# Graph attention layer with normalised input, ELU and residual addition

A Trainium2 kernel in raw Bass, and a series of changes to it. Each change is traced through the code, then its result is given.

A first phase normalises and projects the rows of `x` into a `table` in DRAM. Meanwhile the sync queue loads halves of adjacency rows into rotating buffers, `pack` on the scalar engine turns them into bytes, and vector `max` and `match_replace` steps pick out the edges. `attend_edges` then works unit by unit: `front` computes gather columns, table rows are gathered, `score_edges` and `weigh` form and apply the attention weights, and the tensor engine sums rows in PSUM. `normalise`, `grow` and `finish` divide by the softmax sum and apply ELU, and `x` is added by accumulating DMAs before or during the output store. Counting semaphores order every engine and DMA, with small rings such as three `facts` slots and four `result` slots.

## The inputs

The reference program's inputs, by name, type and shape:

~~~text
x: float32 [6144, 512]
adj: int32 [6144, 6144]
L0_gnn_W: float32 [8, 512, 64]
L0_gnn_a1: float32 [8, 64]
L0_gnn_a2: float32 [8, 64]
~~~

## The kernel

This version passes the check below. Parts that the changes do not touch are left out, as marked.

~~~python
import concourse.bass as bass
from concourse import mybir
from contextlib import ExitStack
F32 = mybir.dt.float32
BF16 = mybir.dt.bfloat16
I32 = mybir.dt.int32
ALU = mybir.AluOpType
ACT = mybir.ActivationFunctionType
AX = mybir.AxisListType
P = 128
N = 6144
D = 512
H = 8
F = 64
HF = H * F
TILES = N // P
KC = D // P
TABLE = HF + H
EPS = 1e-5
ALPHA = 0.2
NEG_BIG = -9e15
FLAG_SPREAD = 60.0
STEP = 1 << 14
INFO = 2 + 2 * H
GROUP = 1024
GROUPS = N // GROUP
XB = 6
EARLY = 30
HALF = N // 2
COPY_TILES, COPY_ROWS = 2, 8
COPIED = tuple(range(0, 22, COPY_TILES)) + (46,)
PACK = 4
def cuts(shares, inside=(), narrowest=8):
    marks = {0, N} | set(range(0, N, 512)) | set(inside)
    marks |= {narrowest * round(N * (k / shares) ** 2 / narrowest) for k in range(1, shares)}
    marks = sorted(marks)
    kept = [0]
    for m in marks[1:]:
        if m - kept[-1] >= narrowest:
            kept.append(m)
    return list(zip(kept[:-1], kept[1:]))
def even_shares(shares):
    marks = [max(8 * PACK * (k > 0), N * k * k // (shares * shares)) for k in range(shares + 1)]
    return list(zip(marks[:-1], marks[1:]))
class Visit:
    def __init__(self, tile, lo, hi, segments, slots, blocks, kind, place, first, last):
        self.tile, self.lo, self.hi, self.slots = tile, lo, hi, slots
        self.direct, self.rest = blocks
        self.segments = [s for s in segments if lo <= s[0] < hi]
        self.kind, self.place, self.first, self.last = kind, place, first, last
def edge_blocks(tile):
    for start, blocks in ((38, (2, 1)), (32, (1, 2)), (22, (3, 1)), (16, (2, 2)), (12, (3, 2)), (10, (2, 3)), (8, (4, 2)),
                          (7, (3, 3)), (5, (5, 2)), (4, (5, 3)), (3, (6, 3)), (2, (6, 4))):
        if tile >= start:
            return blocks
# ... lines 56 to 71 left out
VISITS = make_visits()
V = len(VISITS)
SLOTS = {"A": 40, "B": 24, "C": 16}
COUNT = {"A": 8, "B": 12, "C": 36}
FIRST = {"A": 0, "B": 8, "C": 20}
SEGMENTS = max(len(v.segments) for v in VISITS)
LAYOUTS = {1: even_shares(16), 2: even_shares(8), 12: even_shares(4)}
DIRECT = max(v.direct for v in VISITS)
WIDEST = 10
EARLY_VISITS = next(k for k, v in enumerate(VISITS) if v.tile >= EARLY)
EARLY_KINDS = (("A", 0, 8), ("B", 8, 20), ("C", 20, EARLY_VISITS))
# ... lines 83 to 104 left out
UNITS = make_units()
U = len(UNITS)
GROUPED = [u for u in UNITS if u.last]
BLOCKS = max(u.blocks for u in UNITS)
RESTS = max(u.rests for u in UNITS)
# ... lines 110 to 116 left out
def broadcast_rows(ap, rows=P):
    return bass.AP(tensor=ap.tensor, offset=ap.offset, ap=[[0, rows]] + list(ap.ap))
def S1(sb):
    return sb["s12"][:, 0]
def S2(sb):
    return sb["s12"][:, 1]
def layout_of(t):
    return max(k for k in LAYOUTS if k <= t)
def segments_of(t):
    return [(lo // PACK, hi // PACK) for lo, hi in LAYOUTS[layout_of(t)]]
def buffer_of(i):
    return i % 6 if i < 2 * EARLY else (i - 2 * EARLY) % 3
def occupant(i):
    return max((k for k in range(i) if buffer_of(k) == buffer_of(i)), default=None)
def adj_landed(i):
    return 16 * sum(buffer_of(k) == buffer_of(i) for k in range(i + 1))
def steps_of(t):
    return sum(2 * (v.slots // 8) - 1 for v in VISITS if v.tile == t)
def cut_count(t):
    return sum(steps_of(s) for s in range(1, t))
def copy_nodes(queue, sb, x, out, t):
    rows = slice(t * P, (t + COPY_TILES) * P)
    queue.dma_start(out[rows].rearrange("(p r) d -> p (r d)", r=COPY_ROWS),
                    x[rows].rearrange("(p r) d -> p (r d)", r=COPY_ROWS)).then_inc(sb["copied"], 16)
def lies_in_output(unit):
    return all(t - t % COPY_TILES in COPIED for t in range(unit.tile, unit.tile + unit.tiles))
def load_adj(sp, sb, adj, i):
    u, t = buffer_of(i), i // 2
    if occupant(i) is not None:
        sp.wait_ge(sb["checked"], occupant(i) + 1)
        if occupant(i) < 2:
            sp.wait_ge(sb["keyed"], 1)
    sp.dma_start(sb["adj_rows"][u][:], adj[t * P:(t + 1) * P, i % 2 * HALF:(i % 2 + 1) * HALF]).then_inc(sb["adj_loaded"][u], 16)
def pack(nc, act, sb, t, half):
    i = 2 * t + half
    act.wait_ge(sb["adj_loaded"][buffer_of(i)], adj_landed(i))
    if t >= 3:
        act.wait_ge(sb["searched"], t - 2)
    if i:
        act.wait_ge(sb["checked"], i)
    words = sb["packed"][:, t % 2, half * HALF // PACK:(half + 1) * HALF // PACK]
    nc.scalar.activation(words.bitcast(mybir.dt.uint8), sb["adj_rows"][buffer_of(i)][:], ACT.Square, bias=sb["eight"][:], scale=-17.0,
                         accum_out=sb["sums"][:, t, half:half + 1]).then_inc(sb["checked"], 1)
def greatest(nc, dve, sb, t, n):
    lo, hi = segments_of(t)[n]
    dve.wait_ge(sb["checked"], 2 * t + 1 if hi <= HALF // PACK else 2 * t + 2)
    if n == 0 and t >= 3:
        dve.wait_ge(sb["cands_ready"], t - 2)
    ins = nc.vector.max(sb["best"][:, t % 2, 8 * n:8 * n + 8], sb["packed"][:, t % 2, lo:hi])
    if n == len(segments_of(t)) - 1:
        ins.then_inc(sb["best_found"], 1)
def search(nc, dve, sb, t, n):
    lo, hi = segments_of(t)[n]
# ... lines 170 to 173 left out
    if n == len(segments_of(t)) - 1:
        ins.then_inc(sb["searched"], 1)
def rank(nc, dve, sb, t, n):
    cut = cut_count(t)
    for v in (v for v in VISITS if v.tile == t):
# ... lines 179 to 189 left out
        if n % 2 == 0:
            nc.vector.max(best, part).then_inc(sb["cut_step"], 1)
        else:
            nc.vector.match_replace(part, best, part, 0.0).then_inc(sb["cut_step"], 1)
        return
def shares_of(t):
    visits = [v for v in VISITS if v.tile == t]
    return [(v, [lo for lo, _ in LAYOUTS[layout_of(t)]].index(v.lo), len(v.segments)) for v in visits]
def by_byte(array, first, segments):
    return array[:, 8 * PACK * first:8 * PACK * (first + segments)].rearrange("p (b w) -> p b w", b=PACK)
def rise(nc, dve, sb, t):
# ... lines 201 to 203 left out
    for v, first, segments in shares_of(t):
        places = sb["places"][:, t % 2, 8 * first:8 * (first + segments)].unsqueeze(1).to_broadcast([P, PACK, 8 * segments])
        ins = nc.vector.scalar_tensor_tensor(by_byte(sb["risen"], first, segments), places, float(PACK),
                                             by_byte(sb["bases"][layout_of(t)], first, segments), ALU.mult, ALU.add)
    ins.then_inc(sb["rose"], 1)
def candidates(nc, dve, sb, t):
    dve.wait_ge(sb["rose"], t)
    if t >= 3:
        dve.wait_ge(sb["cut_step"], cut_count(t - 1))
    for v, first, segments in shares_of(t):
        found = sb["best"][:, t % 2, 8 * first:8 * (first + segments)].bitcast(mybir.dt.uint8).rearrange("p (w b) -> p b w", b=PACK)
        ins = nc.vector.scalar_tensor_tensor(by_byte(sb["cands"][:, t % 2], first, segments), found, 81.0,
                                             by_byte(sb["risen"], first, segments), ALU.is_equal, ALU.mult)
    ins.then_inc(sb["cands_ready"], 1)
def scan_step(nc, dve, sb, t, n, first):
    segments = len(segments_of(t))
    if n < segments:
# ... lines 221 to 231 left out
def rank_last(nc, dve, sb, t):
    rise(nc, dve, sb, t)
    candidates(nc, dve, sb, t)
    for n in range(steps_of(t)):
        rank(nc, dve, sb, t, n)
# ... lines 237 to 242 left out
def scan_cost(t, n):
    segments = segments_of(t)
    lo, hi = segments[n % len(segments)]
    return 0.3 + 0.00107 * (hi - lo)
def setup(nc, sb, x, adj, W, a1, a2):
    with ExitStack() as ctx:
        a_rows = ctx.enter_context(nc.sbuf_tensor("a_rows", [P, 2, H, F], F32))
        product = ctx.enter_context(nc.sbuf_tensor("product", [P, 2, 2, H, F], F32))
        w_loaded, a_loaded, ones_set = (ctx.enter_context(nc.semaphore(n)) for n in ("w_loaded", "a_loaded", "ones_set"))
        product_done, folded = (ctx.enter_context(nc.semaphore(n)) for n in ("product_done", "folded"))
# ... lines 253 to 283 left out
        def _(dve):
            def fold(kc):
                dve.wait_ge(product_done, kc + 1)
                nc.vector.tensor_reduce(sb["Wa"][:, kc, :], product[:, kc % 2].rearrange("p a h f -> p (a h) f"),
                                        AX.X, ALU.add).then_inc(folded, 1)
            dve.wait_ge(a_loaded, 32)
            for kc in range(KC):
                dve.wait_ge(w_loaded, 16 * KC)
                if kc >= 2:
                    dve.wait_ge(folded, kc - 1)
                nc.vector.tensor_tensor(product[:, kc % 2], sb["W"][:, kc, :].rearrange("p (h f) -> p h f", h=H)
                                        .unsqueeze(1).to_broadcast([P, 2, H, F]), a_rows[:], ALU.mult).then_inc(product_done, 1)
# ... lines 296 to 298 left out
def count_early(nc, dve, sb, crowd_done, shares, filled, counted):
    E, n = EARLY_VISITS, [0]
    used = {kind: sb["used" + kind] for kind, _, _ in EARLY_KINDS}
    degree, listed, empty, rising, in_slots, in_rows = (sb[name] for name in ("degree", "listed", "empty", "rising_col", "in_slots", "in_rows"))
    def did(ins):
        n[0] += 1
        ins.then_inc(counted, 1)
    def settle():
        dve.wait_ge(counted, n[0])
    dve.wait_ge(crowd_done, shares)
    dve.wait_ge(sb["cut_step"], cut_count(EARLY))
    dve.wait_ge(sb["checked"], 2 * EARLY)
    for kind, v0, v1 in EARLY_KINDS:
        did(nc.vector.tensor_scalar(used[kind][:], sb["info" + kind][:, 0:v1 - v0, 0:SLOTS[kind]], 0.0, None, ALU.is_gt))
# ... lines 313 to 334 left out
def project_and_scan(nc, sb, x, adj, table, out):
    x_rows, x_loaded = sb["x_rows"], sb["x_loaded"]
    HB = 3
# ... lines 338 to 350 left out
    with ExitStack() as ctx:
        def buf(name, shape, dtype=F32):
            return ctx.enter_context(nc.sbuf_tensor(name, shape, dtype))
        def psum(name, shape):
            return ctx.enter_context(nc.psum_tensor(name, shape, F32))
        def sem(name):
            return ctx.enter_context(nc.semaphore(name))
# ... lines 358 to 394 left out
            def moments(t):
                if t < TILES:
                    dve.wait_ge(x_loaded[t % XB], 16 * (t // XB + 1))
                    nc.vector.bn_stats(stats[:, t], x_rows[:, t % XB]).then_inc(stats_done, 1)
            def scale(t):
                if t < TILES:
                    dve.wait_ge(std_done, t + 1)
                    nc.vector.reciprocal(rstd[:, t:t + 1], std[:, t:t + 1]).then_inc(rstd_done, 1)
# ... lines 403 to 413 left out
            def longest(n):
                which, j, lo, hi = searches[n]
                dve.wait_ge(sb["keyed"], 1)
                nc.vector.max(crowd[:, which % 2, 8 * j:8 * j + 8], keys[:, lo:hi]).then_inc(segments_done, 1)
# ... lines 418 to 460 left out
            def deviation(t):
                if t < TILES:
                    act.wait_ge(squares_done, t + 1)
                    nc.scalar.activation(std[:, t:t + 1], squares[:, t:t + 1], ACT.Sqrt, bias=eps[:], scale=1.0 / D).then_inc(std_done, 1)
# ... lines 465 to 503 left out
            def turn(t):
                if t < TILES:
                    pe.wait_ge(norm_done, t + 1)
                    if t >= 2:
                        pe.wait_ge(normedT_done, t - 1)
                    for kc in range(KC):
                        mm = nc.tensor.transpose(psT[:, t % 2, kc], normed[:, t % 2, kc * P:(kc + 1) * P], sb["ident"][:])
                    mm.then_inc(transposed, 1)
# ... lines 512 to 525 left out
        def _(pool):
# ... lines 527 to 532 left out
            for v0, v1 in runs(0, V, lambda v: v.direct):
                ins = nc.gpsimd.memset(sb["taken"][:, v0:v1], float(VISITS[v0].direct))
            ins.then_inc(filled, 1)
            pool.wait_ge(consts_set, 4)
            def spread(t):
                if t >= TILES:
                    return
                pool.wait_ge(stats_done, t + 1)
                nc.gpsimd.tensor_tensor(both[:, t], stats[:, t, 0:3], stats[:, t, 3:6], ALU.add).then_inc(moment_step, 1)
                nc.gpsimd.tensor_tensor(gap[:, t, 0:1], stats[:, t, 4:5], stats[:, t, 1:2], ALU.subtract).then_inc(moment_step, 1)
                pool.wait_ge(moment_step, 4 * t + 2)
# ... lines 544 to 546 left out
                pool.wait_ge(moment_step, 4 * t + 4)
                nc.gpsimd.tensor_tensor(squares[:, t:t + 1], both[:, t, 2:3], gap[:, t, 2:3], ALU.add).then_inc(squares_done, 1)
            def offset(t):
                if t >= TILES:
# ... lines 551 to 555 left out
            def add_up(t):
                pool.wait_ge(h_copied, t + 1)
                if t >= 1:
                    pool.wait_ge(added, t)
                nc.gpsimd.tensor_tensor(sb["node_sum"][:], sb["node_sum"][:], h_rows[:, t % HB, 0:HF], ALU.add).then_inc(added, 1)
            for t in range(3):
                spread(t)
# ... lines 563 to 570 left out
def plan(nc, sb, table):
    E, kinds = EARLY_VISITS, EARLY_KINDS
    with ExitStack() as ctx:
        def buf(name, shape, dtype=F32):
            return ctx.enter_context(nc.sbuf_tensor(name, shape, dtype))
        def sem(name):
            return ctx.enter_context(nc.semaphore(name))
# ... lines 578 to 582 left out
        psA = ctx.enter_context(nc.psum_tensor("psA", [P, 512], F32))
        psB = ctx.enter_context(nc.psum_tensor("psB", [P, 512], F32))
        psC = ctx.enter_context(nc.psum_tensor("psC2", [P, 512], F32))
        psD = ctx.enter_context(nc.psum_tensor("psD2", [P, 512], F32))
# ... lines 587 to 591 left out
        def _(pool):
            nc.gpsimd.memset(mean_row[:, 1], 0.0)
            nc.gpsimd.affine_select(out=sb["earlier"][:], in_=sb["ones"][:], compare_op=ALU.is_gt, fill=0.0,
                                    base=0, pattern=[[1, P]], channel_multiplier=-1).then_inc(made, 1)
            nc.gpsimd.iota(sb["row_no"][:], [[0, 1]], base=1, channel_multiplier=1, allow_small_or_imprecise_dtypes=True).then_inc(made, 1)
        @block.vector
        def _(dve):
            n = [0]
            def did(ins):
                n[0] += 1
                ins.then_inc(step, 1)
            def settle():
                dve.wait_ge(step, n[0])
# ... lines 605 to 660 left out
        def _(pe):
# ... lines 662 to 668 left out
            nc.tensor.matmul(psD[:, 0:2 * H], sb["ones"][0:H, :], ext[:], start=True, stop=True).then_inc(summed, 1)
            nc.tensor.matmul(psC[:, 0:HF], sb["ones"][:], sb["node_sum"][:], start=True, stop=True).then_inc(summed, 1)
        @block.sync
        def _(sp):
            sp.wait_ge(mean_ready, 1)
            sp.dma_start(table[N + 1:N + 2], mean_row[:, 0]).then_inc(stored, 16)
            sp.dma_start(table[0:1], mean_row[:, 1]).then_inc(stored, 16)
            sp.wait_ge(stored, 32)
def attend_edges(nc, sb, x, adj, table, out):
    AHEAD, TURNS, RING, LOW = 3, 4, 36, HF // 2
    late = next(u for u, w in enumerate(UNITS) if w.tile >= EARLY)
    COUNTED = late - 6
# ... lines 681 to 686 left out
    E = next(k for k, v in enumerate(VISITS) if v.tile >= EARLY)
# ... lines 688 to 698 left out
    with ExitStack() as ctx:
        def buf(name, shape, dtype=F32):
            return ctx.enter_context(nc.sbuf_tensor(name, shape, dtype))
        def psum(name, shape):
            return ctx.enter_context(nc.psum_tensor(name, shape, F32))
        def sem(name):
            return ctx.enter_context(nc.semaphore(name))
# ... lines 706 to 712 left out
        column = buf("list_column", [P, AHEAD, RESTS], mybir.dt.uint32)
        nodes = buf("nodes", [P, RING, TABLE])
        to_row = buf("to_row", [P, TURNS, RESTS, P])
        score = buf("score", [P, 3, BLOCKS, H])
        recip, agg = buf("recip", [P, 2, H]), buf("agg", [P, 2, 2, HF])
        result = buf("result", [P, 4, 2, HF])
        used, degree, half, listed, empty = (buf(n, [P, LV] + more) for n, more in (
            ("late_used", [SLOTS["C"]]), ("late_degree", []), ("late_half", []), ("late_listed", []), ("late_empty", [])))
        rising, late_sums, worst, flag_f = buf("late_rising", [P, LV, DIRECT]), buf("late_sums", [P, LV]), buf("worst", [P, 1]), buf("flag_f", [1, 1])
        psC, psP = psum("psC", [P, 512]), psum("psP", [P, 2, 3, 512])
        psW = psum("psW", [P, 64, H])
        gathered = [sem(f"gathered{u}") for u in range(AHEAD)]
        x_added, stored, laid = ([sem(f"{n}{u}") for u in range(4)] for n in ("x_added", "out_stored", "out_added"))
# ... lines 726 to 729 left out
        turned, weights, weighted, summed = sem("turned"), sem("weights"), sem("weighted"), sem("rows_summed")
        weights_kept = sem("weights_kept")
        below_done, agg_done, grown_done = sem("below_done"), sem("agg_done"), sem("grown_done")
        recips, bent = sem("recips"), sem("bent")
        late_step, late_counted, late_placed, late_planned = sem("late_step"), sem("late_counted"), sem("late_placed"), sem("late_planned")
        worst_ready, worst_summed, late_cleared = sem("worst_ready"), sem("worst_summed"), sem("late_cleared")
        block = ctx.enter_context(nc.Block())
        xt = x.rearrange("(t p) d -> p t d", p=P)
        ot = out.rearrange("(t p) d -> p t d", p=P)
        def out_written(g):
            return 16 * sum(lies_in_output(v) == lies_in_output(GROUPED[g]) for v in GROUPED[g % 4:g + 1:4])
        owned = [sum(w.n for w in UNITS[:u]) for u in range(U + 1)]
        def landed(u):
            return 16 * sum(w.blocks for w in UNITS[u % AHEAD:u + 1:AHEAD])
        def looked(array, w, more=INFO):
            width = w.slots + more
            return array[:, 0:w.rests * width].rearrange("p (q c) -> p q c", c=width)
        def by_head(ap):
            return ap.rearrange("p q (h f) -> p q h f", h=H)
        def by_half(ap):
            return ap.rearrange("p a (h f) -> p a h f", f=F)
        def by_part(ap, w):
            return ap.rearrange("p (a k) h -> p a k h", a=w.n)
        def group_of(g):
            w = GROUPED[g]
            return w, UNITS.index(w)
        @block.gpsimd
        def _(pool):
            nc.gpsimd.iota(edge_no[:], [[1, longest * P]], base=0, channel_multiplier=0, allow_small_or_imprecise_dtypes=True).then_inc(made, 1)
            nc.gpsimd.iota(list_no[:], [[P, longest]], base=0, channel_multiplier=1, allow_small_or_imprecise_dtypes=True).then_inc(made, 1)
            nc.gpsimd.memset(rising[:], 0.0).then_inc(late_cleared, 1)
            def add_x(g):
                w, o = GROUPED[g], g % 4
                pool.wait_ge(bent, g + 1)
                if lies_in_output(w):
                    if g == 0:
                        pool.wait_ge(sb["copied"], 16 * len(COPIED))
                    nc.gpsimd.dma_start(ot[:, w.tile:w.tile + w.tiles], result[:, o, 0:w.tiles], accum_op=ALU.add).then_inc(laid[o], 16)
                else:
                    nc.gpsimd.dma_start(result[:, o, 0:w.tiles], xt[:, w.tile:w.tile + w.tiles], accum_op=ALU.add).then_inc(x_added[o], 16)
            for u, w in enumerate(UNITS):
                k = u % AHEAD
# ... lines 772 to 791 left out
        @block.sync
        def _(sp):
            for u in range(U):
                for i in range(2 * EARLY + 3, 2 * TILES):
                    if max(0, act_round[i - 3 - 2 * EARLY]) == u:
                        load_adj(sp, sb, adj, i)
            for k in range(4):
                sp.wait_ge(stored[k], 16 * sum(not lies_in_output(w) for w in GROUPED[k::4]))
                sp.wait_ge(laid[k], 16 * sum(lies_in_output(w) for w in GROUPED[k::4]))
        @block.scalar
        def _(act):
            def square(u):
                if u >= U:
# ... lines 805 to 810 left out
                for i, v in enumerate(w.parts):
                    nc.scalar.activation(owner[:, u % 2, i * w.rest * P:(i + 1) * w.rest * P], edge_no[:, 0:w.rest * P], ACT.Square,
                                         bias=sb["neg_centre"][:, v:v + 1]).then_inc(squared, 1)
            def facts_out(u):
                if u >= U:
# ... lines 816 to 825 left out
            def grow(g):
                w, o = GROUPED[g], g % 4
                act.wait_ge(agg_done, g + 1)
                if g >= 4:
                    act.wait_ge(laid[o] if lies_in_output(GROUPED[g - 4]) else stored[o], out_written(g - 4))
                nc.scalar.activation(result[:, o, 0:w.tiles], agg[:, g % 2, 0:w.tiles], ACT.Relu, scale=-1.0).then_inc(below_done, 1)
                act.wait_ge(below_done, g + 1)
                nc.scalar.activation(result[:, o, 0:w.tiles], result[:, o, 0:w.tiles], ACT.Exp, scale=-1.0).then_inc(grown_done, 1)
            def store(u):
                if u < 0 or not UNITS[u].last or lies_in_output(UNITS[u]):
                    return
                g, w = UNITS[u].group, UNITS[u]
                act.wait_ge(x_added[g % 4], out_written(g))
                act.dma_start(ot[:, w.tile:w.tile + w.tiles], result[:, g % 4, 0:w.tiles]).then_inc(stored[g % 4], 16)
            act.wait_ge(made, 1)
            square(0)
# ... lines 842 to 850 left out
            for u, w in enumerate(UNITS):
                due = [item for item, r in zip(act_items, act_round) if r == u]
                act.wait_ge(shifted, u + 1)
                nc.scalar.activation(psW[:, 0:w.blocks], score[:, 2, 0:w.blocks], ACT.Exp).then_inc(weights, 1)
                nc.scalar.activation(nodes[:, node_at[u]:node_at[u] + w.blocks, HF:TABLE], score[:, 2, 0:w.blocks], ACT.Exp).then_inc(weights_kept, 1)
                facts_out(u + 3)
                square(u + 4)
# ... lines 858 to 868 left out
        def _(dve):
            dve.wait_ge(made, 2)
            def own(u):
                if u >= U:
                    return
                w = UNITS[u]
                for i, v in enumerate(w.parts):
                    span = slice(i * w.rest * P, (i + 1) * w.rest * P)
                    dve.wait_ge(squared, owned[u] + i + 1)
                    nc.vector.tensor_scalar(owner[:, u % 2, span], owner[:, u % 2, span], sb["half_sq"][:, v:v + 1],
                                            None, ALU.is_lt).then_inc(owners, 1)
            def front(u):
                if u >= U:
                    return
                w = UNITS[u]
                s, q = w.slots, w.rests
                rows = looked(facts[:, u % AHEAD], w, 2)
                pick = chosen[:, 0:q * s].rearrange("p (q s) -> p q s", s=s)
                dve.wait_ge(facts_done, u + 1)
                nc.vector.tensor_tensor(slot[:, 0:q].rearrange("p (a r) -> p a r", a=w.n),
                                        list_no[:, 0:w.rest].unsqueeze(1).to_broadcast([P, w.n, w.rest]),
                                        rows[:, :, s].rearrange("p (a r) -> p a r", a=w.n), ALU.subtract).then_inc(front_step, 1)
                dve.wait_ge(front_step, 3 * u + 1)
                nc.vector.tensor_tensor(pick, edge_no[:, 0:s].unsqueeze(1).to_broadcast([P, q, s]),
                                        slot[:, 0:q].unsqueeze(2).to_broadcast([P, q, s]), ALU.is_equal).then_inc(front_step, 1)
                dve.wait_ge(front_step, 3 * u + 2)
                nc.vector.tensor_tensor(pick, pick, rows[:, :, 0:s], ALU.mult).then_inc(front_step, 1)
                dve.wait_ge(front_step, 3 * u + 3)
                if u >= AHEAD:
                    dve.wait_ge(gathered[u % AHEAD], landed(u - AHEAD))
                with nc.allow_low_precision(reason="whole numbers, of which one at most is not zero"):
                    nc.vector.tensor_reduce(column[:, u % AHEAD, 0:q], pick, AX.X, ALU.add).then_inc(columns, 1)
            def turn(u):
                if u >= U:
                    return
                w = UNITS[u]
                q, s = w.rests, w.slots
                if u >= TURNS:
                    dve.wait_ge(summed, u - TURNS + 1)
                dve.wait_ge(facts_done, u + 1)
                nc.vector.tensor_tensor(to_row[:, u % TURNS, 0:q], edge_no[:, 1:P + 1].unsqueeze(1).to_broadcast([P, q, P]),
                                        looked(facts[:, u % AHEAD], w, 2)[:, :, s + 1:s + 2].to_broadcast([P, q, P]),
                                        ALU.is_equal).then_inc(turned, 1)
            def score_edges(u):
                w = UNITS[u]
                k, b, n0 = u % AHEAD, w.blocks, node_at[u]
                dve.wait_ge(gathered[k], landed(u))
                dve.wait_ge(sides_done, u + 1)
                nc.vector.tensor_tensor(score[:, 0, 0:b], nodes[:, n0:n0 + b, HF:TABLE], sides[:, k, 0:b, 0:H], ALU.add).then_inc(added_s, 1)
                dve.wait_ge(added_s, u + 1)
                nc.vector.scalar_tensor_tensor(score[:, 1, 0:b], score[:, 0, 0:b], ALPHA, score[:, 0, 0:b],
                                               ALU.mult, ALU.max).then_inc(leaky, 1)
                dve.wait_ge(leaky, u + 1)
                if u >= 1:
                    dve.wait_ge(weights_kept, u)
                nc.vector.tensor_tensor(score[:, 2, 0:b], score[:, 1, 0:b], sides[:, k, 0:b, H:2 * H], ALU.subtract).then_inc(shifted, 1)
            def weigh(u):
                w = UNITS[u]
                n0 = node_at[u]
                dve.wait_ge(weights, u + 1)
                for lo, hi in ((0, w.directs), (w.directs, w.blocks)):
                    rows = by_head(nodes[:, n0 + lo:n0 + hi, 0:HF])
                    nc.vector.tensor_tensor(rows, rows, psW[:, lo:hi].unsqueeze(3).to_broadcast([P, hi - lo, H, F]),
                                            ALU.mult).then_inc(weighted, 1)
            def normalise(g):
                w, u = group_of(g)
                o = g % 2
                dve.wait_ge(summed, u + 1)
                nc.vector.reciprocal(recip[:, 0:w.tiles], psP[:, o, 1:1 + w.tiles, LOW:TABLE - LOW]).then_inc(recips, 1)
                dve.wait_ge(recips, g + 1)
                if g >= 2:
                    dve.wait_ge(bent, g - 1)
                for k, sums in enumerate((psP[:, o, 0, 0:w.tiles * LOW].rearrange("p (a d) -> p a d", a=w.tiles), psP[:, o, 1:1 + w.tiles, 0:LOW])):
                    ins = nc.vector.tensor_tensor(by_half(agg[:, o, 0:w.tiles, k * LOW:(k + 1) * LOW]), by_half(sums),
                                                  recip[:, 0:w.tiles, k * H // 2:(k + 1) * H // 2].unsqueeze(3)
                                                  .to_broadcast([P, w.tiles, H // 2, F]), ALU.mult)
                ins.then_inc(agg_done, 1)
            def finish(g):
                w, o = GROUPED[g], g % 4
                dve.wait_ge(grown_done, g + 1)
                nc.vector.scalar_tensor_tensor(result[:, o, 0:w.tiles], result[:, o, 0:w.tiles], -1.0, agg[:, g % 2, 0:w.tiles],
                                               ALU.add, ALU.max).then_inc(bent, 1)
            steps = [0]
            def did(ins):
                steps[0] += 1
                ins.then_inc(late_step, 1)
            def settle():
                dve.wait_ge(late_step, steps[0])
            def count_late():
                info, s, flags = sb["infoC"], SLOTS["C"], sb["flags"]
                dve.wait_ge(sb["cut_step"], cut_count(TILES))
                dve.wait_ge(sb["checked"], 2 * TILES)
                dve.wait_ge(late_cleared, 1)
                did(nc.vector.tensor_scalar(used[:], info[:, E0:E0 + LV, 0:s], 0.0, None, ALU.is_gt))
                for v0, v1 in runs(E, V, lambda v: v.direct):
                    d = VISITS[v0].direct
                    did(nc.vector.tensor_copy(rising[:, v0 - E:v1 - E, 0:d], info[:, v0 - FIRST["C"]:v1 - FIRST["C"], 0:d]))
                settle()
                did(nc.vector.tensor_reduce(degree[:], used[:], AX.X, ALU.add))
                did(nc.vector.tensor_reduce(late_sums[:], sb["sums"][:, EARLY:TILES], AX.X, ALU.add))
                settle()
                did(nc.vector.tensor_scalar(late_sums[:], late_sums[:], -64.0 * N, None, ALU.add))
                did(nc.vector.tensor_tensor(listed[:], degree[:], sb["taken"][:, E:V], ALU.subtract))
                did(nc.vector.tensor_scalar(empty[:], degree[:], 0.0, None, ALU.is_equal))
                settle()
                nc.vector.tensor_scalar(listed[:], listed[:], 0.0, None, ALU.max).then_inc(late_counted, 1)
                did(nc.vector.scalar_tensor_tensor(rising[:, :, 0:1], empty[:].unsqueeze(2), float(N + 1), rising[:, :, 0:1],
                                                   ALU.mult, ALU.add))
                did(nc.vector.scalar_tensor_tensor(flags[:, EARLY:TILES], degree[:], 17.0, late_sums[:],
                                                   ALU.mult, ALU.not_equal))
                dve.wait_ge(late_counted, 1)
                did(nc.vector.tensor_scalar(half[:], listed[:], 0.5, None, ALU.mult))
                settle()
                did(nc.vector.tensor_copy(sb["column"][:, E:V], rising[:]))
                did(nc.vector.tensor_tensor(sb["half_sq"][:, E:V], half[:], half[:], ALU.mult))
            def place_late():
                info, s, flags = sb["infoC"], SLOTS["C"], sb["flags"]
                settle()
                dve.wait_ge(late_placed, 1)
                did(nc.vector.scalar_tensor_tensor(sb["neg_centre"][:, E:V], psC[:, 0:LV], 1.0, half[:], ALU.mult, ALU.add))
                did(nc.vector.tensor_tensor(info[:, E0:E0 + LV, s:s + 1], psC[:, 0:LV].unsqueeze(2),
                                            sb["taken"][:, E:V].unsqueeze(2), ALU.subtract))
                for v0, v1 in runs(E, V, lambda v: v.rest):
                    did(nc.vector.tensor_scalar(flags[:, TILES + v0:TILES + v1], psC[:, LV + v0 - E:LV + v1 - E],
                                                float(P * VISITS[v0].rest), None, ALU.is_gt))
                settle()
                nc.vector.tensor_scalar(sb["neg_centre"][:, E:V], sb["neg_centre"][:, E:V], -1.0, 0.5,
                                        ALU.mult, ALU.add).then_inc(late_planned, 1)
                nc.vector.tensor_reduce(worst[:], flags[:], AX.X, ALU.max).then_inc(worst_ready, 1)
            own(0)
            own(1)
            front(0)
            turn(0)
            own(2)
            front(1)
            turn(1)
            for u in range(U):
                front(u + 2)
                score_edges(u)
                own(u + 3)
                if u >= 2 and UNITS[u - 2].last:
                    finish(UNITS[u - 2].group)
                weigh(u)
                turn(u + 2)
                if u >= 1 and UNITS[u - 1].last:
                    normalise(UNITS[u - 1].group)
                for (t, n), r in zip(dve_items, dve_round):
                    if r == u:
                        scan_step(nc, dve, sb, t, n, EARLY)
                if u == COUNTED:
                    rank_last(nc, dve, sb, TILES - 1)
                    count_late()
                if u == COUNTED + 1:
                    place_late()
            finish(UNITS[U - 2].group)
            normalise(UNITS[U - 1].group)
            finish(UNITS[U - 1].group)
            dve.wait_ge(worst_summed, 1)
            nc.vector.tensor_scalar(flag_f[:], psC[0:1, 0:1], 0.0, None, ALU.is_gt).then_inc(late_step, 1)
            dve.wait_ge(late_step, steps[0] + 1)
# ... lines 1029 to 1081 left out
def lay_out_s2(nc, sb, s2_rows):
    BATCH = 4
    with ExitStack() as ctx:
        s2T = ctx.enter_context(nc.sbuf_tensor([H, N], F32))
        ps = ctx.enter_context(nc.psum_tensor([P, 2, 512], F32))
        transposed = ctx.enter_context(nc.semaphore())
        copied = ctx.enter_context(nc.semaphore())
        copied_odd = ctx.enter_context(nc.semaphore("copied_odd"))
        stored = ctx.enter_context(nc.semaphore())
        stored_too = ctx.enter_context(nc.semaphore("stored_too"))
# ... lines 1092 to 1101 left out
        def _(dve):
            for b in range(0, TILES // BATCH, 2):
                dve.wait_ge(transposed, b + 1)
                nc.vector.tensor_copy(s2T[:, b * 512:(b + 1) * 512], ps[0:H, 0]).then_inc(copied, 1)
        @block.scalar
        def _(act):
            for b in range(1, TILES // BATCH, 2):
                act.wait_ge(transposed, b + 1)
                nc.scalar.activation(s2T[:, b * 512:(b + 1) * 512], ps[0:H, 1], ACT.Copy).then_inc(copied_odd, 1)
        @block.sync
        def _(sp):
            sp.wait_ge(copied, TILES // BATCH // 2)
            sp.wait_ge(copied_odd, TILES // BATCH // 2)
            sp.dma_start(s2_rows[0:H // 2], s2T[0:H // 2]).then_inc(stored, 16)
            sp.wait_ge(stored, 16)
        @block.gpsimd
        def _(pool):
# ... lines 1119 to 1122 left out
def dense_attention(nc, sb, x, adj, table, s2_rows, out):
    PAIR = 2
    PAIRS = H // PAIR
    BANKS = N // 512
    with ExitStack() as ctx:
        s2b = ctx.enter_context(nc.sbuf_tensor([P, PAIR, N], F32))
        h_pair = ctx.enter_context(nc.sbuf_tensor([P, TILES, PAIR * F], F32))
        adj_rows = ctx.enter_context(nc.sbuf_tensor([P, N], I32))
        barred = ctx.enter_context(nc.sbuf_tensor([P, N], F32))
        probs = ctx.enter_context(nc.sbuf_tensor([P, PAIR, N], F32))
        small = ctx.enter_context(nc.sbuf_tensor([P, PAIR, 4], F32))
        rowmax = ctx.enter_context(nc.sbuf_tensor([P, PAIR], F32))
        rowsum = ctx.enter_context(nc.sbuf_tensor([P, PAIR], F32))
        recip = ctx.enter_context(nc.sbuf_tensor([P, PAIR], F32))
        probsT = ctx.enter_context(nc.sbuf_tensor([P, 2, 512], F32))
        x_part = ctx.enter_context(nc.sbuf_tensor([P, PAIR * F], F32))
        fin = ctx.enter_context(nc.sbuf_tensor([P, 4, PAIR * F], F32))
        psT = ctx.enter_context(nc.psum_tensor([P, 2, 512], F32))
        psO = ctx.enter_context(nc.psum_tensor([P, 2, 512], F32))
        sem = lambda name: ctx.enter_context(nc.semaphore(name))
# ... lines 1143 to 1152 left out
        def _(sp):
            sp.sem_inc(stored, 16)
            with sp.Fori(0, PAIRS) as g:
# ... lines 1156 to 1160 left out
                with sp.Fori(0, TILES) as t:
                    step = g * TILES + t
                    sp.wait_ge(barred_done, step + 1)
                    sp.dma_start(adj_rows[:], adjt[bass.ds(t, 1)][0]).then_inc(adj_loaded, 16)
                    sp.wait_ge(fin_done, step + 1)
                    sp.dma_start(x_part[:], x.rearrange("(t p) d -> t p d", p=P)[bass.ds(t, 1)][0][:, bass.ds(g * PAIR * F, PAIR * F)]
                                 ).then_inc(x_loaded, 16)
                    sp.wait_ge(fin_done, step + 2)
                    sp.dma_start(out.rearrange("(t p) d -> t p d", p=P)[bass.ds(t, 1)][0][:, bass.ds(g * PAIR * F, PAIR * F)],
                                 fin[:, 3]).then_inc(stored, 16)
            sp.wait_ge(stored, 16 * PAIRS * TILES + 16)
        @block.vector
        def _(dve):
            for ahead in (fin_done, barred_done, scores_done, fin_neg):
                dve.sem_inc(ahead, 1)
            with dve.Fori(0, PAIRS) as g:
                with dve.Fori(0, TILES) as t:
                    step = g * TILES + t
                    dve.wait_ge(pair_loaded, 48 * g + 48)
                    dve.wait_ge(adj_loaded, 16 * step + 16)
                    dve.wait_ge(scores_done, 2 * step + 1)
                    nc.vector.tensor_scalar(barred[:], adj_rows[:], 0.0, NEG_BIG, ALU.is_le, ALU.mult).then_inc(barred_done, 1)
                    dve.wait_ge(barred_done, step + 2)
                    dve.wait_ge(summed_bank, 2 * BANKS * step + 1)
                    for u in range(PAIR):
                        s1 = S1(sb)[:, bass.ds(t, 1), bass.ds(g * PAIR + u, 1)].rearrange("p a b -> p (a b)")
                        nc.vector.scalar_tensor_tensor(probs[:, u], barred[:], s1, s2b[:, u], ALU.add, ALU.add).then_inc(scores_done, 1)
                        dve.wait_ge(scores_done, 2 * step + u + 2)
                        nc.vector.scalar_tensor_tensor(probs[:, u], probs[:, u], ALPHA, probs[:, u],
                                                       ALU.mult, ALU.max).then_inc(leaky_done, 1)
                        dve.wait_ge(leaky_done, 2 * step + u + 1)
                        nc.vector.tensor_reduce(small[:, u, 0:1], probs[:, u], AX.X, ALU.max).then_inc(max_part, 1)
                        dve.wait_ge(max_part, 2 * step + u + 1)
                        nc.vector.tensor_scalar(rowmax[:, u:u + 1], small[:, u, 0:1], -1.0, None, ALU.mult).then_inc(max_done, 1)
# ... lines 1195 to 1204 left out
                    dve.wait_ge(fin_part, 3 * step + 1)
                    dve.wait_ge(stored, 16 * step + 16)
                    for u in range(PAIR):
                        nc.vector.tensor_scalar(fin[:, 0, u * F:(u + 1) * F], psO[:, u, 0:F], recip[:, u:u + 1], None,
# ... lines 1209 to 1259 left out
def build(nc, x, adj, W, a1, a2, out):
    table = nc.dram_tensor("table", (N + 2, TABLE), F32).ap()
    s2_rows = nc.dram_tensor("s2_rows", (H, N), F32).ap()
    with ExitStack() as ctx:
        def buf(name, shape, dtype=F32):
            return ctx.enter_context(nc.sbuf_tensor(name, shape, dtype))
# ... lines 1266 to 1268 left out
        with ExitStack() as edges:
            def tmp(name, shape, dtype=F32):
                sb[name] = edges.enter_context(nc.sbuf_tensor(name, shape, dtype))
# ... lines 1272 to 1294 left out
            for name in ("keyed", "best_found", "searched", "checked", "cands_ready", "cut_step", "rose"):
                sb[name] = edges.enter_context(nc.semaphore(name))
            sb["copied"] = edges.enter_context(nc.semaphore("nodes_copied"))
            sb["adj_loaded"] = [edges.enter_context(nc.semaphore(f"adj_loaded{u}")) for u in range(6)]
            with ExitStack() as scan:
                for name, shape, dtype in (("W", [P, KC, HF], F32), ("Wa", [P, KC, 2 * H], F32), ("x_rows", [P, XB, D], F32),
                                           ("digits", [P, N], F32), ("node_sum", [P, HF], F32), ("adj_rows3", [P, HALF], I32),
                                           ("adj_rows4", [P, HALF], I32), ("adj_rows5", [P, HALF], I32)):
                    sb[name] = scan.enter_context(nc.sbuf_tensor("sb_" + name, shape, dtype))
                sb["adj_rows"] = [sb[f"adj_rows{k}"] for k in range(6)]
                sb["x_loaded"] = [scan.enter_context(nc.semaphore(f"x_loaded{u}")) for u in range(XB)]
                for kind, v0, v1 in EARLY_KINDS:
                    sb["used" + kind] = scan.enter_context(nc.sbuf_tensor("used" + kind, [P, v1 - v0, SLOTS[kind]], F32))
                for name, shape in (("degree", [P, EARLY_VISITS]), ("listed", [P, EARLY_VISITS]), ("empty", [P, EARLY_VISITS]),
                                    ("rising_col", [P, EARLY_VISITS, DIRECT]), ("in_slots", [P, EARLY]), ("in_rows", [P, EARLY])):
                    sb[name] = scan.enter_context(nc.sbuf_tensor(name, shape, F32))
# ... lines 1311 to 1318 left out
_INS = ['x', 'adj', 'L0_gnn_W', 'L0_gnn_a1', 'L0_gnn_a2']
_OUTS = [((6144, 512), 'float32')]
def kernel(**inputs):
# ... lines 1322 to 1327 left out
    for name in _INS:
        a = _np.ascontiguousarray(inputs[name])
        arrays[f"in_{name}_dram"] = a
        args.append(nc.dram_tensor(f"in_{name}_dram", a.shape, _mybir.dt.from_np(a.dtype), kind="ExternalInput").ap())
    for i, (shape, dtype) in enumerate(_OUTS):
        dt = _mybir.dt.from_np(_np.dtype(dtype))
        args.append(nc.dram_tensor(f"out_{i}_dram", shape, dt, kind="ExternalOutput").ap())
# ... lines 1335 to 1339 left out
~~~

## The check

Each version is built for the chip and then run in the instruction-level simulator with its race detector on. The run must end, and the outputs must be finite and agree with the reference within bounds. A version can fail by a data race (a PSUM bank conflict among them), a semaphore race, a deadlock, NaN or inf, wrong values, a read of memory that it has not written, or a refusal by the build. The simulator fills memory that was never written with NaN and refuses most reads of bytes that still belong to an earlier tile.

## Change 1, to the kernel above

~~~diff
--- before.py
+++ after.py
@@ -28,7 +28,8 @@
 EARLY = 30
 HALF = N // 2
 COPY_TILES, COPY_ROWS = 2, 8
-COPIED = tuple(range(0, 22, COPY_TILES)) + (46,)
+COPIED = tuple(range(0, 22, COPY_TILES))
+KEPT = 4
 PACK = 4
 def cuts(shares, inside=(), narrowest=8):
     marks = {0, N} | set(range(0, N, 512)) | set(inside)
@@ -140,6 +141,8 @@
                     x[rows].rearrange("(p r) d -> p (r d)", r=COPY_ROWS)).then_inc(sb["copied"], 16)
 def lies_in_output(unit):
     return all(t - t % COPY_TILES in COPIED for t in range(unit.tile, unit.tile + unit.tiles))
+def kept(unit):
+    return unit.tile >= TILES - KEPT
 def load_adj(sp, sb, adj, i):
     u, t = buffer_of(i), i // 2
     if occupant(i) is not None:
@@ -716,6 +719,7 @@
         score = buf("score", [P, 3, BLOCKS, H])
         recip, agg = buf("recip", [P, 2, H]), buf("agg", [P, 2, 2, HF])
         result = buf("result", [P, 4, 2, HF])
+        x_kept = sb["adj_rows"][0][:, 0:KEPT * HF].bitcast(F32).rearrange("p (t d) -> p t d", t=KEPT)
         used, degree, half, listed, empty = (buf(n, [P, LV] + more) for n, more in (
             ("late_used", [SLOTS["C"]]), ("late_degree", []), ("late_half", []), ("late_listed", []), ("late_empty", [])))
         rising, late_sums, worst, flag_f = buf("late_rising", [P, LV, DIRECT]), buf("late_sums", [P, LV]), buf("worst", [P, 1]), buf("flag_f", [1, 1])
@@ -733,6 +737,7 @@
         recips, bent = sem("recips"), sem("bent")
         late_step, late_counted, late_placed, late_planned = sem("late_step"), sem("late_counted"), sem("late_placed"), sem("late_planned")
         worst_ready, worst_summed, late_cleared = sem("worst_ready"), sem("worst_summed"), sem("late_cleared")
+        x_here, bare = sem("x_here"), sem("bare")
         block = ctx.enter_context(nc.Block())
         xt = x.rearrange("(t p) d -> p t d", p=P)
         ot = out.rearrange("(t p) d -> p t d", p=P)
@@ -760,6 +765,8 @@
             nc.gpsimd.memset(rising[:], 0.0).then_inc(late_cleared, 1)
             def add_x(g):
                 w, o = GROUPED[g], g % 4
+                if kept(w):
+                    return
                 pool.wait_ge(bent, g + 1)
                 if lies_in_output(w):
                     if g == 0:
@@ -795,6 +802,12 @@
                 for i in range(2 * EARLY + 3, 2 * TILES):
                     if max(0, act_round[i - 3 - 2 * EARLY]) == u:
                         load_adj(sp, sb, adj, i)
+            sp.wait_ge(sb["checked"], 1 + max(i for i in range(2 * TILES) if buffer_of(i) == 0))
+            sp.dma_start(x_kept, xt[:, TILES - KEPT:TILES]).then_inc(x_here, 16)
+            for g, w in enumerate(GROUPED):
+                if kept(w):
+                    sp.wait_ge(bent, g + 1)
+                    sp.dma_start(ot[:, w.tile:w.tile + w.tiles], result[:, g % 4, 0:w.tiles]).then_inc(stored[g % 4], 16)
             for k in range(4):
                 sp.wait_ge(stored[k], 16 * sum(not lies_in_output(w) for w in GROUPED[k::4]))
                 sp.wait_ge(laid[k], 16 * sum(lies_in_output(w) for w in GROUPED[k::4]))
@@ -832,7 +845,7 @@
                 act.wait_ge(below_done, g + 1)
                 nc.scalar.activation(result[:, o, 0:w.tiles], result[:, o, 0:w.tiles], ACT.Exp, scale=-1.0).then_inc(grown_done, 1)
             def store(u):
-                if u < 0 or not UNITS[u].last or lies_in_output(UNITS[u]):
+                if u < 0 or not UNITS[u].last or lies_in_output(UNITS[u]) or kept(UNITS[u]):
                     return
                 g, w = UNITS[u].group, UNITS[u]
                 act.wait_ge(x_added[g % 4], out_written(g))
@@ -946,8 +959,17 @@
             def finish(g):
                 w, o = GROUPED[g], g % 4
                 dve.wait_ge(grown_done, g + 1)
-                nc.vector.scalar_tensor_tensor(result[:, o, 0:w.tiles], result[:, o, 0:w.tiles], -1.0, agg[:, g % 2, 0:w.tiles],
-                                               ALU.add, ALU.max).then_inc(bent, 1)
+                ins = nc.vector.scalar_tensor_tensor(result[:, o, 0:w.tiles], result[:, o, 0:w.tiles], -1.0, agg[:, g % 2, 0:w.tiles],
+                                                     ALU.add, ALU.max)
+                if not kept(w):
+                    ins.then_inc(bent, 1)
+                    return
+                ins.then_inc(bare, 1)
+                first = w.tile - (TILES - KEPT)
+                dve.wait_ge(x_here, 16)
+                dve.wait_ge(bare, 1 + sum(kept(v) for v in GROUPED[:g]))
+                nc.vector.tensor_tensor(result[:, o, 0:w.tiles], result[:, o, 0:w.tiles], x_kept[:, first:first + w.tiles],
+                                        ALU.add).then_inc(bent, 1)
             steps = [0]
             def did(ins):
                 steps[0] += 1
~~~

The last `KEPT` tiles leave the copy and accumulate paths: their `x` rows are loaded into `adj_rows[0]`, added in `finish` on the vector engine, and stored from the sync queue. Two things are to be checked: whether `adj_rows[0]` has no adjacency use left from the load of `x_kept` onward, and whether `bent` and `stored` counts match the right group at every wait.

`buffer_of(i)` gives buffer 0 to halves 0, 6, up to 54 and 60, 63, up to 93. `pack` waits for `adj_landed(i)` and for `checked` at i, then adds one, so 94 means that load 93 has landed and been read. The sync queue waits for exactly 94; loads 94 and 95 use buffers 1 and 2. The view takes 4 * 512 = 2048 of 3072 words. Kept units have indices of at least `late`, so `count_late`, in round `late - 6`, has already waited for `checked` at 96 before any kept `finish` asks for `x_here`.

Each `finish(g)` raises `bent` once. For a kept group the addition raises it, after `bare` has counted the ELU step, so g + 1 means a full `result` and a finished read of `agg`.

`COPIED` covers tiles 0 to 21 and kept tiles begin at 44, so no kept group satisfies `lies_in_output`. `add_x` and `store` skip it, and one sync store adds 16 to `stored[g % 4]`. That is the 16 which `out_written` and the closing waits count for it.

Verdict: it passes the check.

Result: the version passed the check.

## Change 2, on top of change 1

This one passes the check and is taken as given; a later change starts from it.

~~~diff
--- before.py
+++ after.py
@@ -1024,14 +1024,17 @@
             own(2)
             front(1)
             turn(1)
+            front(2)
             for u in range(U):
-                front(u + 2)
                 score_edges(u)
+                if u == COUNTED + 1:
+                    place_late()
                 own(u + 3)
                 if u >= 2 and UNITS[u - 2].last:
                     finish(UNITS[u - 2].group)
                 weigh(u)
                 turn(u + 2)
+                front(u + 3)
                 if u >= 1 and UNITS[u - 1].last:
                     normalise(UNITS[u - 1].group)
                 for (t, n), r in zip(dve_items, dve_round):
@@ -1040,8 +1043,6 @@
                 if u == COUNTED:
                     rank_last(nc, dve, sb, TILES - 1)
                     count_late()
-                if u == COUNTED + 1:
-                    place_late()
             finish(UNITS[U - 2].group)
             normalise(UNITS[U - 1].group)
             finish(UNITS[U - 1].group)
~~~

## Change 3, on top of change 1

~~~diff
--- before.py
+++ after.py
@@ -1032,6 +1032,7 @@
                     finish(UNITS[u - 2].group)
                 weigh(u)
                 turn(u + 2)
+                front(u + 3)
                 if u >= 1 and UNITS[u - 1].last:
                     normalise(UNITS[u - 1].group)
                 for (t, n), r in zip(dve_items, dve_round):
@@ -1040,8 +1041,6 @@
                 if u == COUNTED:
                     rank_last(nc, dve, sb, TILES - 1)
                     count_late()
-                if u == COUNTED + 1:
-                    place_late()
             finish(UNITS[U - 2].group)
             normalise(UNITS[U - 1].group)
             finish(UNITS[U - 1].group)
~~~

The vector loop gains a `front(u + 3)` call after `turn(u + 2)`, beside the `front(u + 2)` at its head, and the `place_late` call is taken out. Two things are to be checked: whether the counts of `front_step` and `columns` match the unit that each wait names, and whether `late_planned` and `worst_ready` are raised for every engine that waits on them.

Before the loop run `front(0)` and `front(1)`. Round 0 runs `front(2)` at its head and `front(3)` after `turn(2)`; round 1 opens with `front(3)` again. Each call adds 3 to `front_step`, which four calls bring to 12. The repeated call writes `slot`, which will make 13, and then executes `dve.wait_ge(front_step, 3 * u + 1)`, which asks for 10. The first `front(3)` already met that, so the `is_equal` step reads `slot` unordered with the write just issued.

The Trainium skill's VectorE page says that the drain does not make a same-engine read-after-write safe. This first pair rewrites equal values, but `front(4)` in the same round writes new ones, and its waits for 13, 14 and 15 are met before it starts. `columns` also rises twice per unit from unit 3 on.

In the printed lines `late_planned` and `worst_ready` are raised only inside `place_late`, which no printed line now calls. That second fault belongs to round `COUNTED + 1`, near the first unit of tile 30; the race on `slot` comes in round 1.

Verdict: it fails with a data race.

Result: the version failed with a data race.

~~~text
RaceCondition: Single-core race (core 0)
READ(slot) without proper synchronization with prior op WRITE(slot) which is DVE instruction #916, but this READ is only synchronized with DVE instructions through #911.
Prior Instruction I-6567 : DVE TensorTensor wait:S[facts_done]>=4 out=[dt.float32@slot_set:[[6, 128], [1, 6]]] in=[dt.float32@list_no_set:[[4, 128], [0, 2], [1, 3]], dt.float32@facts_set+40:[[756, 128], [42, 6]]] op=AluOpType.subtract  update:S[front_step]++1
Current Instruction I-6569 : DVE TensorTensor wait:S[front_step]>=10 out=[dt.float32@chosen_set:[[240, 128], [1, 240]]] in=[dt.float32@edge_no_set:[[512, 128], [0, 6], [1, 40]], dt.float32@slot_set:[[6, 128], [1, 6], [0, 40]]] op=AluOpType.is_equal  update:S[front_step]++1
~~~

## Change 4, on top of change 2

~~~diff
--- before.py
+++ after.py
@@ -959,17 +959,8 @@
             def finish(g):
                 w, o = GROUPED[g], g % 4
                 dve.wait_ge(grown_done, g + 1)
-                ins = nc.vector.scalar_tensor_tensor(result[:, o, 0:w.tiles], result[:, o, 0:w.tiles], -1.0, agg[:, g % 2, 0:w.tiles],
-                                                     ALU.add, ALU.max)
-                if not kept(w):
-                    ins.then_inc(bent, 1)
-                    return
-                ins.then_inc(bare, 1)
-                first = w.tile - (TILES - KEPT)
-                dve.wait_ge(x_here, 16)
-                dve.wait_ge(bare, 1 + sum(kept(v) for v in GROUPED[:g]))
-                nc.vector.tensor_tensor(result[:, o, 0:w.tiles], result[:, o, 0:w.tiles], x_kept[:, first:first + w.tiles],
-                                        ALU.add).then_inc(bent, 1)
+                nc.vector.scalar_tensor_tensor(result[:, o, 0:w.tiles], result[:, o, 0:w.tiles], -1.0, agg[:, g % 2, 0:w.tiles],
+                                               ALU.add, ALU.max).then_inc(bent, 1)
             steps = [0]
             def did(ins):
                 steps[0] += 1
~~~

`finish` now ends, for every group, with the one `scalar_tensor_tensor` that raises `bent`; the waits on `x_here` and `bare` and the addition of `x_kept` are removed. Two things are to be checked: whether the load into `x_kept` is complete before its bytes in `adj_rows[0]` are used again, and whether `result` holds the full output of a kept group when `bent` releases its store.

The sync queue still waits for `checked` at 94 and loads 4 tiles of `x` into `x_kept`, raising `x_here`. No printed wait names `x_here` any more. In `attend_edges` no adjacency load follows into `adj_rows[0]`, whose last half is 93, and no instruction reads `x_kept`. The load is therefore neither disturbed nor used there.

`grow` leaves exp(min(agg, 0)) in `result`, and the remaining `scalar_tensor_tensor` subtracts 1 and takes the maximum with `agg`. That is the ELU alone. `bent` still rises once per group, so every count matches and the run proceeds. `add_x` returns at `if kept(w):` before its accumulating DMA, and `COPIED` covers only tiles 0 to 21, so `out` holds no copied `x` for tiles 44 to 47 either. In the version it starts from, the removed `tensor_tensor` was the only place where these groups received `x`.

At `bent` g + 1 the sync queue stores `result` as it stands. The output rows of every kept group lack the whole residual term, so they hold wrong values.

Verdict: it gives wrong values.

Result: the version gave wrong values.

~~~text
output 0 (6144, 512): relative error 2.176e-01 (under 2e-2 is asked for); farthest at (5766, 367): -0.6889312267303467 for 3.9832496643066406
~~~
